# A change to a kernel

A Trainium2 kernel in raw Bass. Each change is traced through the code before it is run; then its result is given, and at the end why.

## The inputs

From the reference program:

~~~python
kernel_name = 'mk_flamingo_gated_d2_seqx_r8_b1e6e2'
~~~

The reference program's inputs, by name, type and shape:

~~~text
x: float32 [4, 256, 256]
ctx_512: float32 [4, 256, 64]
g_xattn: float32 [2]
g_ffn: float32 [2]
L0_xattn_Wq: float32 [64, 64]
L0_xattn_Wk: float32 [64, 64]
L0_xattn_gamma_raw: float32 []
L0_ffn_Wr: float32 [16, 256]
L0_ffn_br: float32 [16]
L0_ffn_W1: float32 [1024, 256]
L0_ffn_W2: float32 [256, 1024]
L1_xattn_Wq: float32 [2048, 256]
L1_xattn_w_kc_q: float32 [16, 128, 192]
L1_xattn_w_kc_kv: float32 [16, 128, 64]
L1_xattn_W_qr: float32 [16, 192, 64]
L1_xattn_W_kr: float32 [16, 64, 64]
L1_xattn_Wo: float32 [256, 2048]
L1_ffn_router_w: float32 [32, 256]
L1_ffn_e_bias: float32 [32]
L1_ffn_W_gate: float32 [32, 256, 128]
L1_ffn_W_up: float32 [32, 256, 128]
L1_ffn_W_down: float32 [32, 128, 256]
L1_ffn_shared_gate: float32 [256, 256]
L1_ffn_shared_up: float32 [256, 256]
L1_ffn_shared_down: float32 [256, 256]
~~~

## The kernel

This version passes the check below. Parts that the changes do not touch are left out, as marked.

~~~python
from contextlib import ExitStack
import concourse.bass as bass
import numpy as np
from concourse import mybir
F32 = mybir.dt.float32
F16 = mybir.dt.float16
ALU = mybir.AluOpType
ACT = mybir.ActivationFunctionType
AX = mybir.AxisListType
P = 128
B, S, D = 4, 256, 256
T = B * S
NT = T // P
KT = D // P
LN_EPS = 1e-5
BIG, NEG = 3.0e38, -3.0e38
DC = 64
TOP_ADJ = int(S * 0.3)
ROUNDS = (TOP_ADJ + 7) // 8
NBLK, BLK, TOP_BLK = 16, 64, 4
# ... lines 21 to 24 left out
CUT = 64
REST = HALF - CUT
QT = 3
E, EI = 32, 128
TOP_E, GROUPS, TOP_G = 4, 8, 3
GE = E // GROUPS
CAP = -(-5 * T // (4 * E))
ROUTE_SCALE = 2.5
EPT = P // CAP
ST_T = -(-E // EPT)
SLOTS = EPT * CAP
# ... lines 36 to 43 left out
        self.std, self.rstd, self.xn = sem(name + "_std"), sem(name + "_rstd"), sem(name + "_xn")
# ... lines 45 to 77 left out
UP = 64.0
UPW = 256.0
# ... lines 80 to 94 left out
        for at, w, cols in ((0, 0, 2 * CUT), (2 * CUT, 1, 2 * REST)):
            pe.transpose(o[:, at:at + cols], g.WQR[u][0:cols, w, :, :].rearrange("q h r -> q (h r)"),
                         g.ident[0:cols, 0:cols])
        mm = pe.transpose(o[:, DQ:DQ + DC], g.WKR[u][:, :, :].rearrange("d h r -> d (h r)"),
                          g.ident[0:DC, 0:DC])
# ... lines 100 to 161 left out
    for part in range(LOADS):
        load_part(sp, g, i, r, u, part)
def stage_first_layer(nc, g, i):
    with ExitStack() as ctx:
        sb = lambda name, shape, dt=F32: ctx.enter_context(nc.sbuf_tensor(name, shape, dt))
        sem = lambda name: ctx.enter_context(nc.semaphore(name))
# ... lines 168 to 173 left out
        SIM, SIG, A, XA = [g.wide[:, u, :].rearrange("p (t s) -> p t s", t=NT) for u in range(4)]
# ... lines 175 to 199 left out
        MK = sb("MK", [P, NT, NBLK], F16)
# ... lines 201 to 231 left out
        with nc.Block() as block:
# ... lines 233 to 263 left out
            def _(pool):
                pool.memset(g.ident[:, :], 0.0).then_inc(id_zero, 1)
                pool.wait_ge(id_zero, 1)
                pool.affine_select(out=g.ident[:, :], in_=g.ident[:, :], compare_op=ALU.not_equal,
                                   fill=1.0, base=0, pattern=[[-1, P]],
                                   channel_multiplier=1).then_inc(id_ok, 1)
# ... lines 270 to 312 left out
            def _(pe):
                def bank(n):
# ... lines 315 to 416 left out
                def result(b, n):
# ... lines 418 to 420 left out
                    for j in range(2):
                        for o in (2 * n, 2 * n + 1):
                            mm = pe.matmul(g.ps[:, YB, D * j:D * j + D], HT[b % 2][:, o, j * P:(j + 1) * P],
                                           W2T[:, o, :], start=(o == 0 and j == 0), stop=(o == HID // P - 1),
                                           skip_group_check=True)
# ... lines 426 to 474 left out
            def _(act):
                def bank(n):
# ... lines 477 to 481 left out
                def projection(h):
                    act.activation(V[:, 512 * h:512 * h + 512], bank(N_V[h])[0:DC, :], ACT.Copy,
                                   scale=1.0 / 16.0).then_inc(emptied, 1)
# ... lines 485 to 509 left out
                for h in range(2):
                    act.activation(g.KH[:, 512 * h:512 * h + 512], bank(N_KV + h), ACT.Copy,
                                   scale=-1.0).then_inc(hi_ok, 1)
                for n in range(3):
                    act.activation(g.shT[:, n, :, :], bank(N_SH + n), ACT.Copy,
                                   scale=UPW if n == 2 else 1.0).then_inc(emptied, 1)
# ... lines 516 to 567 left out
            def _(dve):
                def first(b):
# ... lines 570 to 596 left out
                def second(b):
                    dve.wait_ge(y_ps, b + 1)
                    for j in range(2):
                        t = 2 * b + j
                        dve.scalar_tensor_tensor(out=g.X[:, t, :], in0=g.ps[:, YB, D * j:D * j + D],
                                                 scalar=g.gate[:, 2:3], in1=g.X[:, t, :], op0=ALU.mult,
                                                 op1=ALU.add).then_inc(x2_ok, 1)
                    dve.wait_ge(x2_ok, 2 * b + 2)
                    norm_stats(dve, g, n2, b)
                def rest(b):
# ... lines 607 to 633 left out
                for b in range(B):
                    dve.wait_ge(sim_ok, b + 1)
                    for r in range(ROUNDS):
                        for j in range(2):
                            if r > 0:
                                dve.wait_ge(rep_ok, b * (ROUNDS - 1) * 2 + 2 * (r - 1) + j + 1)
                            src = SIM[:, 2 * b + j, :] if r == 0 else work[:, j, :]
                            dve.max(m8[:, j, r, :], src).then_inc(max_ok, 1)
                        if r < ROUNDS - 1:
                            for j in range(2):
                                dve.wait_ge(max_ok, b * ROUNDS * 2 + 2 * r + j + 1)
                                src = SIM[:, 2 * b + j, :] if r == 0 else work[:, j, :]
# ... lines 646 to 686 left out
def stage_latent_attention(nc, g, i):
    with ExitStack() as ctx:
        sb = lambda name, shape, dt=F32: ctx.enter_context(nc.sbuf_tensor(name, shape, dt))
        sem = lambda name: ctx.enter_context(nc.semaphore(name))
# ... lines 691 to 706 left out
        QA, QP, SC, PTB, CXB, FO = 0, 2, 3, 5, 6, 7
# ... lines 708 to 736 left out
        with nc.Block() as block:
# ... lines 738 to 756 left out
            def _(pe):
# ... lines 758 to 772 left out
                def to_context(q, u, n):
# ... lines 774 to 779 left out
                    for h in range(2):
                        rows = slice(DC * h, DC * h + DC)
# ... lines 782 to 792 left out
                def turn(p, t):
                    pe.wait_ge(norm_ok, 8 * p + (t + 1))
                    pe.wait_ge(t_ok, 8 * p + (t + TOK0))
                    for j in range(4):
                        mm = pe.transpose(g.ps[:, PTB, j * P:(j + 1) * P],
                                          PB[t % 2][:, j // 2, (j % 2) * P:(j % 2 + 1) * P], g.ident[:, :])
                    mm.then_inc(t_ps, 1)
# ... lines 800 to 850 left out
            def _(act):
# ... lines 852 to 867 left out
                def turned(p, t):
                    act.wait_ge(t_ps, 8 * p + (t + 1 + TPS0))
                    act.wait_ge(cx_ps, 4 * p + (t // 2 - 1 + CXPS0))
                    act.activation(PTS[t // 2 % 2][:, :, (t % 2) * P:(t % 2 + 1) * P],
                                   g.ps[:, PTB, :].rearrange("p (j n) -> p j n", j=4),
                                   ACT.Copy).then_inc(t_ok, 1)
                def attended(p, b):
                    act.wait_ge(cx_ps, 4 * p + (b + 1 + CXPS0))
                    act.activation(g.XCH[:, bass.ds(p, 1), S * b:S * b + S], g.ps[:, CXB, 0:S],
                                   ACT.Copy).then_inc(cx_hi, 1)
# ... lines 878 to 904 left out
            def _(pool):
# ... lines 906 to 908 left out
                def summed(q, k):
# ... lines 910 to 912 left out
                    pool.tensor_tensor(RO[:, n, x, :], RO[:, n, x, :], TC[x][:, :], ALU.add).then_inc(sum_ok, 1)
                def normalise(p, t):
                    pool.wait_ge(inv_ok, 8 * p + (t + 1))
                    pool.tensor_tensor(PB[t % 2][:, :, :], PB[t % 2][:, :, :],
                                       inv[:, t % 2, :].unsqueeze(2).broadcast_to([P, 2, S]),
                                       ALU.mult).then_inc(norm_ok, 1)
# ... lines 919 to 930 left out
            def _(dve):
                def rotate(q, k):
# ... lines 933 to 937 left out
                    src = batches(g.ps[:, QA + k % 2, :])
                    dve.tensor_tensor(batches(TS[x][:, :]), src, over(g.sinq), ALU.mult).then_inc(sin_ok, 1)
                    dve.tensor_tensor(batches(TC[x][:, :]), src, over(g.cosq), ALU.mult).then_inc(rope_ok, 1)
# ... lines 941 to 951 left out
                def attended(p, b):
                    dve.wait_ge(cx_hi, 4 * p + (b + 1))
                    cols = slice(S * b, S * b + S)
                    dve.tensor_tensor(g.XCL[:, bass.ds(p, 1), cols], g.ps[:, CXB, 0:S],
                                      g.XCH[:, bass.ds(p, 1), cols], ALU.subtract).then_inc(cx_ok, 1)
                def lowest(p, t):
                    dve.wait_ge(s_ps, 8 * p + (t + 1))
                    dve.tensor_reduce(low[:, t % 2, :], g.ps[:, SC + t % 2, :].rearrange("p (h s) -> p h s", h=2),
                                      AX.X, ALU.min).then_inc(low_ok, 1)
# ... lines 961 to 995 left out
def stage_moe(nc, g, i, out):
    with ExitStack() as ctx:
        sb = lambda name, shape, dt=F32: ctx.enter_context(nc.sbuf_tensor(name, shape, dt))
# ... lines 999 to 1010 stand in the diff
        tp = sb("tp", [P, 4, NT * GROUPS])
        GB = sb("GB", [P, NT, GF + GROUPS])
# ... lines 1013 to 1015 left out
        mz = sb("mz", [P, NT, E])
        MB = sb("MB", [P, NT, EF + E])
        MR = sb("MR", [P, NT, EF + E])
        e8 = sb("e8", [P, NT, 8])
        MK = sb("MKE", [P, NT, E])
        MKb = sb("MKb", [P, NT, E], F16)
        wsel = sb("wsel", [P, NT, E])
        wsum = sb("wsum", [P, 3, NT])
        W = sb("W", [P, NT, E])
# ... lines 1025 to 1066 stand in the diff
        with nc.Block() as block:
# ... lines 1068 to 1084 stand in the diff
                sp.wait_ge(stored, 16 * B)
            @block.gpsimd
# ... lines 1087 to 1103 stand in the diff
                    if t >= 4:
                        pe.wait_ge(g.x_done, NT + t - 3)
                    output_share(pe, g, t, range(PAIRS - 1 if t < 4 else 0, PAIRS)).then_inc(out_ps, 1)
                def turn_normed(q):
                    if q >= 2:
                        pe.wait_ge(xt, q - 1)
                    norm_turn(pe, g, n3, q, g.ps[:, 4 + q % 2, :]).then_inc(xt_ps, 1)
                def shared_rows(n):
                    h, o = shared_steps[n]
                    pe.wait_ge(xt, 2 * h + 2)
                    if n >= 2:
                        pe.wait_ge(hs_ok, n - 1)
                    else:
                        pe.wait_ge(g.x_done, NT + 6 + 2 * n)
                    for w in range(2):
                        for k in range(KT):
                            mm = pe.matmul(g.ps[:, 2 * (n % 2) + w, :], g.shT[:, w, k, o * P:(o + 1) * P],
                                           g.XT[:, k, 512 * h:512 * h + 512], start=(k == 0), stop=(k == KT - 1))
                    mm.then_inc(gu_sh, 1)
# ... lines 1123 to 1126 left out
                def logits(b):
                    pe.wait_ge(xt, b + 1)
                    for t in (2 * b, 2 * b + 1):
                        for k in range(KT):
                            mm = pe.matmul(g.ps[:, 6, t * E:(t + 1) * E], g.XT[:, k, t * P:(t + 1) * P],
                                           g.rwT[:, k, :], start=(k == 0), stop=(k == KT - 1))
# ... lines 1133 to 1141 stand in the diff
                turn_normed(B - 1)
                logits(2)
# ... lines 1144 to 1239 stand in the diff
                        scatter(t, n)
                pe.wait_ge(yl_ok, ST_T)
                for t in range(NT):
                    for n in range(ST_T - 1 if t < 4 else 0, ST_T):
                        mm = scatter(t, n)
                    mm.then_inc(acc_ps, 1)
            @block.scalar
            def _(act):
                def turned_norm(q):
                    act.wait_ge(xt_ps, q + 1)
# ... lines 1250 to 1258 stand in the diff
                        act.wait_ge(hs_ok, n - 1)
                    act.activation(SL[n % 2][:, :], g.ps[:, 2 * (n % 2), :], ACT.Silu).then_inc(sl_ok, 1)
                for q in range(B):
                    norm_root(act, g, n3, q)
# ... lines 1263 to 1266 left out
                act.wait_ge(rl_ps, 1)
                act.activation(SG[:, :, :], g.ps[:, 6, 0:NT * E], ACT.Sigmoid).then_inc(sg_ok, 1)
# ... lines 1269 to 1306 stand in the diff
                def link(ins):
                    nonlocal steps
# ... lines 1309 to 1323 stand in the diff
                                             in1=g.X[:, t, :], op0=ALU.mult, op1=ALU.add).then_inc(g.x_done, 1)
                    if t % 2 == 1:
                        dve.wait_ge(g.x_done, NT + t + 1)
# ... lines 1327 to 1341 stand in the diff
                                       ALU.add))
                four = SBI[:, :, :].rearrange("p t (g a b) -> p (t g) a b", a=2, b=2)
                dve.tensor_tensor(hl[:, 0, :, :], four[:, :, :, 0], four[:, :, :, 1], ALU.max)
                link(dve.tensor_tensor(hl[:, 1, :, :], four[:, :, :, 0], four[:, :, :, 1], ALU.min))
                dve.tensor_tensor(tp[:, 0, :], hl[:, 0, :, 0], hl[:, 0, :, 1], ALU.max)
                dve.tensor_tensor(tp[:, 1, :], hl[:, 0, :, 0], hl[:, 0, :, 1], ALU.min)
                link(dve.tensor_tensor(tp[:, 2, :], hl[:, 1, :, 0], hl[:, 1, :, 1], ALU.max))
                link(dve.tensor_tensor(tp[:, 3, :], tp[:, 1, :], tp[:, 2, :], ALU.max))
                dve.wait_ge(c_fill, 3)
                tg = lambda x: x.rearrange("p (t g) -> p t g", t=NT)
                link(dve.tensor_tensor(GB[:, :, GF:], tg(tp[:, 0, :]), tg(tp[:, 3, :]), ALU.add))
                for t in range(NT):
                    last = dve.max(g8[:, t, :], GB[:, t, :])
# ... lines 1355 to 1369 stand in the diff
                                       gm[:, :, :].unsqueeze(3).broadcast_to([P, NT, GROUPS, GE]), ALU.mult))
                link(dve.tensor_scalar(MB[:, :, EF:], mz[:, :, :], 0.0, None, ALU.add))
                for t in range(NT):
                    last = dve.max(e8[:, t, :], MB[:, t, :])
# ... lines 1374 to 1460 stand in the diff
                        dve.scalar_tensor_tensor(out=g.X[:, t, :], in0=g.ps[:, ACC + b, D * (t % 2):D * (t % 2) + D],
                                                 scalar=fin_gate[:, 0:1], in1=g.X[:, t, :], op0=ALU.mult,
                                                 op1=ALU.add).then_inc(fin_ok, 1)
def store_x(nc, g, out):
    with nc.semaphore("stored") as stored, nc.Block() as block:
        @block.sync
        def _(sp):
            sp.dma_start(out.rearrange("b (t p) d -> p (b t) d", p=P), g.X[:, :, :]).then_inc(stored, 16)
            sp.wait_ge(stored, 16)
def build(nc, i, out, stages=4):
    g = Shared()
    with ExitStack() as ctx:
        sb = lambda name, shape, dt=F32: ctx.enter_context(nc.sbuf_tensor(name, shape, dt))
        sem = lambda name: ctx.enter_context(nc.semaphore(name))
        g.ps = ctx.enter_context(nc.psum_tensor("ps", [P, 8, 512], F32))
        g.X = sb("X", [P, NT, D])
        g.XN = sb("XN", [P, NT, D])
# ... lines 1478 to 1480 left out
        g.ident, g.ident16 = sb("ident", [P, P]), sb("ident16", [P, P], F16)
# ... lines 1482 to 1486 left out
        g.shT = sb("shT", [P, 3, KT, SHARED])
        g.rwT = sb("rwT", [P, KT, E])
        g.d_ropeq = sem("d_ropeq")
        g.x_done = sem("x_done")
        with ExitStack() as middle:
# ... lines 1492 to 1503 left out
            g.d_w = [sem("d_w_even"), sem("d_w_odd")]
# ... lines 1505 to 1515 left out
def rope_tables():
# ... lines 1517 to 1519 left out
        return np.repeat(np.sin(f), 2, axis=-1), np.repeat(np.cos(f), 2, axis=-1)
# ... lines 1521 to 1524 left out
    rows = lambda x: np.ascontiguousarray(x.reshape(2, P, DC).transpose(1, 0, 2))
# ... lines 1526 to 1539 left out
~~~

## The check

Each version is built for the chip and then run in the instruction-level simulator with its race detector on. The run must end, and the outputs must be finite and agree with the reference within bounds. A version can fail by a data race, a semaphore race, a deadlock, NaN or inf, wrong values, a read of memory that it has not written, or a refusal by the build. The simulator fills memory that was never written with NaN and refuses most reads of bytes that still belong to an earlier tile.

## Change 1, to the kernel above

~~~diff
--- before.py
+++ after.py
@@ -999,12 +999,13 @@
         sem = lambda name: ctx.enter_context(nc.semaphore(name))
         RING = 5
         GF, EF = 8 - TOP_G, 8 - TOP_E
-        EP = ST_T * EPT
+        QUART = T // P // 2
+        QCOLS = T // QUART
+        LISTS = CAP // 8
+        ROW = D + E
         eb = sb("eb", [P, E])
-        EG = [sb(f"EG{n}", [P, EPT, KT, EI]) for n in range(RING)]
-        EU = [sb(f"EU{n}", [P, EPT, KT, EI]) for n in range(RING)]
+        EGU = [sb(f"EGU{n}", [P, EPT, KT, 2, EI]) for n in range(RING)]
         ED = [sb(f"ED{n}", [P, EPT, D]) for n in range(RING)]
-        XP = sb("XP", [P, 2, NT, D], F16)
         SG = sb("SG", [P, NT, E])
         SBI = sb("SBI", [P, NT, E])
         hl = sb("hl", [P, 2, NT * GROUPS, 2])
@@ -1025,42 +1026,49 @@
         WR_ = sb("WR_", [P, NT, E])
         out_gate = sb("out_gate", [P, 1])
         fin_gate = sb("fin_gate", [P, 1])
-        WP = sb("WP", [P, NT, 2, EP], F16)
-        place = sb("place", [P, NT, E])
-        ioti = sb("ioti", [P, CAP], mybir.dt.int32)
-        iotf = sb("iotf", [P, CAP])
-        tri = sb("tri", [P, P], F16)
-        ones = sb("ones", [P, P], F16)
-        own = sb("own", [P, EPT])
-        SM = sb("SM", [P, NT, E * CAP], F16)
+        kcoli = sb("kcoli", [P, NT], mybir.dt.int32)
+        kcol = sb("kcol", [P, NT])
+        keys = sb("keys", [P, NT, P], F16)
+        toki = sb("toki", [P, T], mybir.dt.int32)
+        tokf = sb("tokf", [P, T], F16)
+        zero_row = sb("zero_row", [1, ROW])
+        left = sb("left", [P, QCOLS])
+        top = sb("top", [P, CAP])
+        left2 = sb("left2", [E, QUART * CAP])
+        LP = sb("LP", [E, 5 * CAP])
+        PAIRED = E // 2
+        idx = sb("idx", [P, PAIRED], mybir.dt.int32)
+        slot_tok = sb("slot_tok", [P, ST_T])
+        XR = [sb(f"XR{q}", [P, ROW]) for q in range(PAIRED)]
         STT = g.wide[:, :, :].rearrange("p a n -> p (a n)").bitcast(F16)[:, 0:ST_T * T].rearrange(
             "p (n t) -> p n t", n=ST_T)
-        ws = sb("ws", [P, ST_T, 2, EPT])
-        wslot = sb("wslot", [P, ST_T])
-        XG = sb("XG", [P, KT, E * CAP])
+        XG = [sb(f"XG{u}", [P, KT, P]) for u in range(2)]
         SL = [sb(f"SL{u}", [P, 512]) for u in range(2)]
         HS = sb("HS", [P, KT, T])
-        SE = [sb(f"SE{u}", [P, SLOTS]) for u in range(2)]
-        HP = [sb(f"HP{u}", [P, EPT, SLOTS + CAP]) for u in range(2)]
+        SE = [sb(f"SE{u}", [P, EI]) for u in range(2)]
+        HR = [sb(f"HR{u}", [P, EI]) for u in range(2)]
+        HP = sb("HP", [P, 2 * EPT, SLOTS + CAP])
+        rows_dram = nc.dram_tensor("token_rows", [T + 1, ROW], F32).ap()
         YP = sb("YP", [P, ST_T, 2, D], F16)
         count = lambda n: min(EPT, E - EPT * n)
         d_eb, stored, out_ps, gate_ok, xt_ps, xt = map(sem, ["d_eb", "stored", "out_ps", "gate_ok", "xt_ps3", "xt3"])
         n3 = Norm(sem, "n3", 2)
         d_e = [sem(f"d_e{n}") for n in range(RING)]
-        (c_fill, iota_ok, iotf_ok, tri0, tri_ok, own_ok, rl_ps, sg_ok, gu_sh, sl_ok, hs_ok) = map(
-            sem, ["c_fill", "iota_ok", "iotf_ok", "tri0", "tri_ok", "own_ok", "rl_ps",
-                  "sg_ok", "gu_sh", "sl_ok", "hs_ok"])
-        (rt, mk_ok, w_ok, wp_a, wp_b, cnt_ps, place_ok, s_ok, xp_a, xp_b, xg_ps, xg_act, xg_dve, ws_ps,
-         ws_ok) = map(
-            sem, ["rt", "mk_ok2", "w_ok", "wp_a", "wp_b", "cnt_ps", "place_ok", "s_ok", "xp_a", "xp_b",
-                  "xg_ps", "xg_act", "xg_dve", "ws_ps", "ws_ok"])
-        (gu_ps, se_ok, hp_ok, st_ps, st_ok, y_ps, yh_ok, yl_ok, acc_ps, fin_ok, hp0) = map(
-            sem, ["gu_ps", "se_ok", "hp_ok", "st_ps", "st_ok", "y_ps2", "yh_ok", "yl_ok",
+        (c_fill, iota_ok, iotf_ok, keys_ok, zero_ok, rl_ps, sg_ok, gu_sh, sl_ok, hs_ok, d_rows, own_ok) = map(
+            sem, ["c_fill", "iota_ok", "iotf_ok", "keys_ok", "zero_ok", "rl_ps",
+                  "sg_ok", "gu_sh", "sl_ok", "hs_ok", "d_rows", "own_ok"])
+        (rt, mk_ok, w_ok, key_ps, top_ok, list_ps, list_ok, slot_ps, idx_ok, tok_ok, sh_ps, sh_ok) = map(
+            sem, ["rt", "mk_ok2", "w_ok", "key_ps", "top_ok2", "list_ps", "list_ok", "slot_ps", "idx_ok", "tok_ok",
+                  "sh_ps", "sh_ok"])
+        FLIGHT = 4
+        d_g = [sem(f"d_g{q}") for q in range(FLIGHT)]
+        (xt_ps2, xg_ok, gu_ps, se_ok, h_ok, ht_ps, hp_ok, st_ok, y_ps, yh_ok, yl_ok, acc_ps, fin_ok, hp0) = map(
+            sem, ["xt_ps2", "xg_ok", "gu_ps", "se_ok", "h_ok", "ht_ps", "hp_ok", "st_ok", "y_ps2", "yh_ok", "yl_ok",
                   "acc_ps", "fin_ok", "hp0"])
-        chunks = [(0, 11 * CAP), (11 * CAP, 22 * CAP), (22 * CAP, E * CAP)]
-        gathers = [(k, c) for k in range(KT) for c in range(3)]
-        GBANK = [6, 7, 0, 1, 2, 3]
-        GU, Y, STB, ACC, WSB = 0, 2, 6, 4, 5
+        KEYB, LISTB, SLOTB = 6, 0, 1
+        XTB, GU, HTB, Y, SHB, ACC = 0, 2, 4, 6, 4, 0
+        pair_of = lambda n: (EPT * n + count(n) - 1) // 2
+        DOWN_AT = [[n for n in range(ST_T) if pair_of(n) == q - 1] for q in range(PAIRED + 1)]
         TURN_AFTER = (4, 6, 7)
         shared_steps = [(h, o) for h in range(2) for o in range(KT)]
         out_v = out.rearrange("b (t p) d -> p (b t) d", p=P)
@@ -1068,17 +1076,27 @@
             @block.sync
             def _(sp):
                 sp.dma_start(eb[:, :], i["L1_ffn_e_bias"].partition_broadcast(P)).then_inc(d_eb, 16)
-                for n in range(ST_T):
+                def weights(n):
                     c, r = count(n), n % RING
-                    if n >= RING:
-                        sp.wait_ge(y_ps, n - RING + 1)
                     es = slice(EPT * n, EPT * n + c)
-                    sp.dma_start(EG[r][:, 0:c], i["L1_ffn_W_gate"][es].rearrange("e (k p) n -> p e k n", p=P)
-                                 ).then_inc(d_e[r], 16)
-                    sp.dma_start(EU[r][:, 0:c], i["L1_ffn_W_up"][es].rearrange("e (k p) n -> p e k n", p=P)
-                                 ).then_inc(d_e[r], 16)
+                    for w, name in enumerate(("L1_ffn_W_gate", "L1_ffn_W_up")):
+                        sp.dma_start(EGU[r][:, 0:c, :, w, :], i[name][es].rearrange("e (k p) n -> p e k n", p=P)
+                                     ).then_inc(d_e[r], 16)
                     sp.dma_start(ED[r][:, 0:c], i["L1_ffn_W_down"][es].rearrange("e p n -> p e n")
                                  ).then_inc(d_e[r], 16)
+                for n in range(RING):
+                    weights(n)
+                rows_v = rows_dram[0:T, :].rearrange("(t p) d -> p t d", p=P)
+                sp.wait_ge(zero_ok, 1)
+                sp.dma_start(rows_dram[T:T + 1, :], zero_row[:, :]).then_inc(d_rows, 16)
+                for q in range(B):
+                    sp.wait_ge(n3.xn, 2 * q + 2)
+                    sp.dma_start(rows_v[:, 2 * q:2 * q + 2, 0:D], g.XN[:, 2 * q:2 * q + 2, :]).then_inc(d_rows, 16)
+                sp.wait_ge(w_ok, 1)
+                sp.dma_start(rows_v[:, :, D:ROW], W[:, :, :]).then_inc(d_rows, 16)
+                for n in range(RING, ST_T):
+                    sp.wait_ge(y_ps, n - RING + 1)
+                    weights(n)
                 for b in range(B):
                     sp.wait_ge(fin_ok, 2 * b + 2)
                     sp.dma_start(out_v[:, 2 * b:2 * b + 2, :], g.X[:, 2 * b:2 * b + 2, :]).then_inc(stored, 16)
@@ -1087,17 +1105,25 @@
             def _(pool):
                 pool.memset(GB[:, :, 0:GF], BIG).then_inc(c_fill, 1)
                 pool.memset(MB[:, :, 0:EF], BIG).then_inc(c_fill, 1)
-                pool.memset(WP[:, :, :, E:EP], 0.0).then_inc(c_fill, 1)
-                pool.iota(ioti[:, :], [[1, CAP]], base=1, channel_multiplier=0).then_inc(iota_ok, 1)
-                pool.memset(ones[:, :], 1.0).then_inc(tri0, 1)
-                pool.memset(tri[:, :], 1.0).then_inc(tri0, 1)
-                pool.wait_ge(iota_ok, 1)
-                pool.tensor_copy(iotf[:, :], ioti[:, :]).then_inc(iotf_ok, 1)
-                pool.wait_ge(tri0, 2)
-                pool.affine_select(out=tri[:, :], in_=tri[:, :], compare_op=ALU.is_gt, fill=0.0, base=0,
-                                   pattern=[[1, P]], channel_multiplier=-1).then_inc(tri_ok, 1)
-                for u in range(2):
-                    pool.memset(HP[u][:, :, :], 0.0).then_inc(hp0, 1)
+                pool.memset(LP[:, :], 0.0).then_inc(c_fill, 1)
+                pool.memset(zero_row[:, :], 0.0).then_inc(zero_ok, 1)
+                pool.iota(kcoli[:, :], [[-P, NT]], base=T, channel_multiplier=-1).then_inc(iota_ok, 1)
+                pool.iota(toki[:, :], [[1, T]], base=0, channel_multiplier=0).then_inc(iota_ok, 1)
+                pool.wait_ge(iota_ok, 2)
+                pool.tensor_copy(kcol[:, :], kcoli[:, :]).then_inc(iotf_ok, 1)
+                pool.wait_ge(iotf_ok, 1)
+                pool.tensor_tensor(keys[:, :, :], g.ident16[:, :].unsqueeze(1).broadcast_to([P, NT, P]),
+                                   kcol[:, :].unsqueeze(2).broadcast_to([P, NT, P]), ALU.mult).then_inc(keys_ok, 1)
+                pool.tensor_copy(tokf[:, :], toki[:, :]).then_inc(iotf_ok, 1)
+                pool.memset(HP[:, :, :], 0.0).then_inc(hp0, 1)
+                pool.wait_ge(d_rows, 16 * (B + 2))
+                pool.wait_ge(idx_ok, 1)
+                for q in range(PAIRED):
+                    if q >= FLIGHT:
+                        pool.wait_ge(d_g[q % FLIGHT], 16 * (q // FLIGHT))
+                    pool.indirect_dma_start(XR[q][:, :], None, rows_dram[:, :],
+                                            bass.IndirectOffsetOnAxis(ap=idx[:, q:q + 1], axis=0)
+                                            ).then_inc(d_g[q % FLIGHT], 16)
             @block.tensor
             def _(pe):
                 def output(t):
@@ -1133,9 +1159,11 @@
                     return mm
                 def shared_down(t):
                     for k in range(KT):
-                        pe.matmul(acc(t), HS[:, k, t * P:(t + 1) * P], g.shT[:, 2, k, :],
-                                  start=(t % 2 == 0 and k == 0), stop=False, skip_group_check=True)
-                acc = lambda t: g.ps[:, ACC + t // 2, D * (t % 2):D * (t % 2) + D]
+                        mm = pe.matmul(half_bank(SHB, t), HS[:, k, t * P:(t + 1) * P], g.shT[:, 2, k, :],
+                                       start=(k == 0), stop=(k == KT - 1))
+                    if t % 2 == 1:
+                        mm.then_inc(sh_ps, 1)
+                half_bank = lambda first, t: g.ps[:, first + t // 2, D * (t % 2):D * (t % 2) + D]
                 shared_rows(0)
                 logits(0)
                 logits(1)
@@ -1144,96 +1172,100 @@
                 logits(3).then_inc(rl_ps, 1)
                 for n in range(1, 4):
                     shared_rows(n)
-                pe.wait_ge(mk_ok, 2)
-                pe.wait_ge(tri_ok, 1)
+                pe.wait_ge(mk_ok, 1)
+                pe.wait_ge(keys_ok, 1)
                 for t in range(NT):
-                    for m in range(t + 1):
-                        mm = pe.matmul(g.ps[:, 5, t * E:(t + 1) * E], (tri if m == t else ones)[:, :],
-                                       MKb[:, m, :], start=(m == 0), stop=(m == t))
-                mm.then_inc(cnt_ps, 1)
-                pe.wait_ge(place_ok, 1)
-                for t in range(2):
+                    quarter, j = t // 2, t % 2
+                    mm = pe.matmul(g.ps[E * quarter:E * quarter + E, KEYB, j * P:(j + 1) * P], MKb[:, t, :],
+                                   keys[:, t, :], start=True, stop=True)
+                mm.then_inc(key_ps, 1)
+                pe.wait_ge(hs_ok, 2)
+                for t in range(4):
                     shared_down(t)
-                def slot_weights(t):
-                    for n in range(ST_T):
-                        m = CAP * count(n)
-                        mm = pe.matmul(g.ps[0:m, WSB, 2 * EPT * n:2 * EPT * (n + 1)],
-                                       SM[:, t, SLOTS * n:SLOTS * n + m], WP[:, t, :, EPT * n:EPT * n + EPT],
-                                       start=(t == 0 and n == 0), stop=(t == NT - 1), skip_group_check=True)
-                    return mm
+                pe.wait_ge(hs_ok, 3)
+                pe.wait_ge(top_ok, 2 * LISTS - 1)
+                for a in range(QUART):
+                    mm = pe.matmul(g.ps[0:E, LISTB, a * CAP:(a + 1) * CAP], g.ident[:, E * a:E * a + E], top[:, :],
+                                   start=True, stop=True)
+                mm.then_inc(list_ps, 1)
+                pe.wait_ge(list_ok, 2 * LISTS - 1)
+                pe.wait_ge(c_fill, 3)
+                for h in range(2):
+                    pe.matmul(g.ps[DC * h:DC * h + DC, SLOTB, 0:PAIRED], LP[:, 2 * CAP:2 * CAP + DC],
+                              g.ident[0:E, h:h + E:2], start=True, stop=True)
+                for j in range(EPT):
+                    mm = pe.matmul(g.ps[0:SLOTS, SLOTB, PAIRED:PAIRED + ST_T],
+                                   LP[:, (2 - j) * CAP:(2 - j) * CAP + SLOTS],
+                                   g.ident[0:E, j:j + EPT * ST_T:EPT], start=(j == 0), stop=(j == EPT - 1))
+                mm.then_inc(slot_ps, 1)
                 pe.wait_ge(hs_ok, 4)
-                pe.wait_ge(xp_b, B)
-                for t in range(NT):
-                    pe.wait_ge(s_ok, t + 1)
-                    for (k, c), bank in zip(gathers, GBANK):
-                        a, z = chunks[c]
-                        for part in range(2):
-                            mm = pe.matmul(g.ps[:, bank, 0:z - a], XP[:, part, t, k * P:(k + 1) * P],
-                                           SM[:, t, a:z], start=(t == 0 and part == 0),
-                                           stop=(t == NT - 1 and part == 1))
-                    if t == NT - 1:
-                        mm.then_inc(xg_ps, 1)
-                    if t == 4:
-                        pe.wait_ge(wp_b, 1)
-                        pe.wait_ge(c_fill, 3)
-                    if t >= 4:
-                        slot_weights(2 * (t - 4))
-                        mm = slot_weights(2 * (t - 4) + 1)
-                mm.then_inc(ws_ps, 1)
-                def gate_up(n):
-                    r = n % RING
-                    pe.wait_ge(d_e[r], 48 * (n // RING + 1))
-                    if n >= 2:
-                        pe.wait_ge(hp_ok, n - 1)
-                    for j in range(count(n)):
-                        xs = slice((EPT * n + j) * CAP, (EPT * n + j + 1) * CAP)
-                        for w, wt in enumerate((EG[r], EU[r])):
-                            for k in range(KT):
-                                mm = pe.matmul(g.ps[:, GU + n % 2, w * SLOTS + j * CAP:w * SLOTS + (j + 1) * CAP],
-                                               wt[:, j, k, :], XG[:, k, xs], start=(k == 0), stop=(k == KT - 1))
+                for t in range(4, NT):
+                    shared_down(t)
+                def turn_rows(q):
+                    pe.wait_ge(d_g[q % FLIGHT], 16 * (q // FLIGHT + 1))
+                    if q >= 2:
+                        pe.wait_ge(xg_ok, q - 1)
+                    for k in range(KT):
+                        mm = pe.transpose(g.ps[:, XTB + q % 2, k * P:(k + 1) * P], XR[q][:, k * P:(k + 1) * P],
+                                          g.ident[:, :])
+                    mm.then_inc(xt_ps2, 1)
+                def gate_up(q):
+                    pe.wait_ge(xg_ok, q + 1)
+                    if q >= 2:
+                        pe.wait_ge(h_ok, q - 1)
+                    for e in (2 * q, 2 * q + 1):
+                        pe.wait_ge(d_e[e // EPT % RING], 48 * (e // EPT // RING + 1))
+                    for k in range(KT):
+                        for h in range(2):
+                            e = 2 * q + h
+                            mm = pe.matmul(g.ps[DC * h:DC * h + DC, GU + q % 2, 0:2 * EI],
+                                           XG[q % 2][:, k, DC * h:DC * h + DC],
+                                           EGU[e // EPT % RING][:, e % EPT, k, :, :].rearrange("p w n -> p (w n)"),
+                                           start=(k == 0), stop=(k == KT - 1))
                     mm.then_inc(gu_ps, 1)
-                def turn(n):
-                    m = CAP * count(n)
-                    if n >= 2:
-                        pe.wait_ge(st_ok, n - 1)
-                    o = g.ps[0:m, STB + n % 2, :].bitcast(F16)
-                    for t in range(NT):
-                        mm = pe.transpose(o[:, t * P:(t + 1) * P], SM[:, t, SLOTS * n:SLOTS * n + m],
-                                          g.ident16[:, :])
-                    mm.then_inc(st_ps, 1)
+                def turn_hidden(q):
+                    pe.wait_ge(h_ok, q + 1)
+                    if q >= 2:
+                        pe.wait_ge(hp_ok, q - 1)
+                    else:
+                        pe.wait_ge(sh_ok, q + 1)
+                    pe.transpose(g.ps[:, HTB + q % 2, 0:P], HR[q % 2][:, :], g.ident[:, :]).then_inc(ht_ps, 1)
                 def down(n):
                     m = CAP * count(n)
-                    pe.wait_ge(hp_ok, n + 1)
+                    pe.wait_ge(hp_ok, pair_of(n) + 1)
                     if n >= 2:
                         pe.wait_ge(yl_ok, n - 1)
-                    flat = HP[n % 2][:, :, :].rearrange("p j w -> p (j w)")
+                    else:
+                        pe.wait_ge(sh_ok, n + 3)
+                    flat = HP[:, :, :].rearrange("p j w -> p (j w)")
                     for j in range(count(n)):
-                        mm = pe.matmul(g.ps[0:m, Y + n % 2, 0:D], flat[:, SLOTS * j:SLOTS * j + m],
+                        at = EPT * (n % 2) * (SLOTS + CAP) + SLOTS * j
+                        mm = pe.matmul(g.ps[0:m, Y + n % 2, 0:D], flat[:, at:at + m],
                                        ED[n % RING][:, j, :], start=(j == 0), stop=(j == count(n) - 1))
                     mm.then_inc(y_ps, 1)
-                pe.wait_ge(xg_act, 1)
-                turn(0)
-                pe.wait_ge(xg_dve, 1)
-                turn(1)
-                pe.wait_ge(xg_act, 3)
-                pe.wait_ge(xg_dve, 3)
-                for n in range(ST_T):
-                    gate_up(n)
-                    if n + 2 < ST_T:
-                        turn(n + 2)
-                    if n >= 1:
-                        down(n - 1)
-                pe.wait_ge(st_ok, ST_T)
-                pe.wait_ge(ws_ok, 1)
-                for t in range(2, NT):
-                    shared_down(t)
-                down(ST_T - 1)
+                turn_rows(0)
+                turn_rows(1)
+                gate_up(0)
+                for q in range(PAIRED):
+                    if q + 2 < PAIRED:
+                        turn_rows(q + 2)
+                    if q + 1 < PAIRED:
+                        gate_up(q + 1)
+                    turn_hidden(q)
+                    for n in DOWN_AT[q]:
+                        down(n)
+                for n in DOWN_AT[PAIRED]:
+                    down(n)
+                acc = lambda t: half_bank(ACC, t)
                 def scatter(t, n):
                     m = CAP * count(n)
                     for part in range(2):
-                        mm = pe.matmul(acc(t), STT[0:m, n, t * P:(t + 1) * P], YP[0:m, n, part, :], start=False,
+                        mm = pe.matmul(acc(t), STT[0:m, n, t * P:(t + 1) * P], YP[0:m, n, part, :],
+                                       start=(t % 2 == 0 and n == 0 and part == 0),
                                        stop=(n == ST_T - 1 and part == 1), skip_group_check=True)
                     return mm
+                pe.wait_ge(st_ok, ST_T)
+                pe.wait_ge(h_ok, PAIRED)
                 pe.wait_ge(yl_ok, ST_T - 1)
                 for t in range(4):
                     for n in range(ST_T - 1):
@@ -1250,9 +1282,6 @@
                     act.activation(g.XT[:, :, S * q:S * q + S],
                                    g.ps[:, 4 + q % 2, :].rearrange("p (k s) -> p k s", k=KT),
                                    ACT.Copy).then_inc(xt, 1)
-                    act.wait_ge(n3.xn, 2 * q + 2)
-                    act.activation(XP[:, 0, 2 * q:2 * q + 2, :], g.XN[:, 2 * q:2 * q + 2, :], ACT.Copy,
-                                   scale=UP).then_inc(xp_a, 1)
                 def shared_gate(n):
                     act.wait_ge(gu_sh, n + 1)
                     if n >= 2:
@@ -1269,38 +1298,33 @@
                 shared_gate(1)
                 shared_gate(2)
                 shared_gate(3)
-                act.wait_ge(w_ok, 1)
-                act.activation(WP[:, :, 0, 0:E], W[:, :, :], ACT.Copy, scale=UPW).then_inc(wp_a, 1)
-                act.wait_ge(xg_ps, 1)
-                for n, ((k, c), bank) in enumerate(zip(gathers, GBANK)):
-                    if n % 2 == 0:
-                        a, z = chunks[c]
-                        act.activation(XG[:, k, a:z], g.ps[:, bank, 0:z - a], ACT.Copy,
-                                       scale=1.0 / UP).then_inc(xg_act, 1)
+                def rows_turned(q):
+                    act.wait_ge(xt_ps2, q + 1)
+                    if q >= 2:
+                        act.wait_ge(gu_ps, q - 1)
+                    act.activation(XG[q % 2][:, :, :], g.ps[:, XTB + q % 2, 0:D].rearrange("p (k s) -> p k s", k=KT),
+                                   ACT.Copy).then_inc(xg_ok, 1)
+                def gated(q):
+                    act.wait_ge(gu_ps, q + 1)
+                    if q >= 2:
+                        act.wait_ge(h_ok, q - 1)
+                    act.activation(SE[q % 2][:, :], g.ps[:, GU + q % 2, 0:EI], ACT.Silu).then_inc(se_ok, 1)
                 def results(n):
                     m = CAP * count(n)
                     act.wait_ge(y_ps, n + 1)
-                    if n == 0:
-                        act.wait_ge(ws_ok, 1)
-                    act.activation(YP[0:m, n, 0, :], g.ps[0:m, Y + n % 2, 0:D], ACT.Copy,
-                                   scale=wslot[0:m, n:n + 1]).then_inc(yh_ok, 1)
-                def turned(n):
-                    m = CAP * count(n)
-                    act.wait_ge(st_ps, n + 1)
-                    act.wait_ge(st_ok, n)
-                    act.activation(STT[0:m, n, :], g.ps[0:m, STB, :].bitcast(F16), ACT.Copy).then_inc(st_ok, 1)
-                turned(0)
-                for n in range(ST_T):
-                    m = CAP * count(n)
-                    act.wait_ge(gu_ps, n + 1)
-                    if n >= 2:
-                        act.wait_ge(hp_ok, n - 1)
-                    act.activation(SE[n % 2][:, 0:m], g.ps[:, GU + n % 2, 0:m], ACT.Silu).then_inc(se_ok, 1)
-                    if n >= 1:
-                        results(n - 1)
-                    if n % 2 == 0 and n + 2 < ST_T:
-                        turned(n + 2)
-                results(ST_T - 1)
+                    act.activation(YP[0:m, n, 0, :], g.ps[0:m, Y + n % 2, 0:D], ACT.Copy).then_inc(yh_ok, 1)
+                rows_turned(0)
+                rows_turned(1)
+                for q in range(PAIRED):
+                    gated(q)
+                    if q + 2 < PAIRED:
+                        rows_turned(q + 2)
+                    if q >= 1:
+                        for n in DOWN_AT[q - 1]:
+                            results(n)
+                for q in (PAIRED - 1, PAIRED):
+                    for n in DOWN_AT[q]:
+                        results(n)
             @block.vector
             def _(dve):
                 steps = 0
@@ -1309,15 +1333,8 @@
                     steps += 1
                     ins.then_inc(rt, 1)
                     dve.wait_ge(rt, steps)
-                id3 = g.ident[:, 0:SLOTS].rearrange("p (j c) -> p j c", j=EPT)
-                dve.tensor_reduce(own[:, :], id3, AX.X, ALU.add).then_inc(own_ok, 1)
                 link(dve.tensor_scalar(fin_gate[:, :], g.gate[:, 3:4], 1.0 / UPW, None, ALU.mult))
                 link(dve.tensor_scalar(out_gate[:, :], g.gate[:, 1:2], 1.0 / UP, None, ALU.mult))
-                def second_part(q):
-                    t = slice(2 * q, 2 * q + 2)
-                    dve.wait_ge(xp_a, q + 1)
-                    dve.scalar_tensor_tensor(out=XP[:, 1, t, :], in0=g.XN[:, t, :], scalar=UP, in1=XP[:, 0, t, :],
-                                             op0=ALU.mult, op1=ALU.subtract).then_inc(xp_b, 1)
                 for t in range(NT):
                     dve.wait_ge(out_ps, t + 1)
                     dve.scalar_tensor_tensor(out=g.X[:, t, :], in0=g.ps[:, OUT_BANKS[t % 4], 0:D], scalar=out_gate[:, 0:1],
@@ -1327,15 +1344,12 @@
                         norm_stats(dve, g, n3, t // 2)
                         norm_inverse(dve, g, n3, t // 2)
                         norm_apply(dve, g, n3, t // 2)
-                    elif t >= 4:
-                        second_part(t // 2 - 2)
                 def shared(n):
                     h, o = shared_steps[n]
                     dve.wait_ge(sl_ok, n + 1)
                     dve.tensor_tensor(HS[:, o, 512 * h:512 * h + 512], SL[n % 2][:, :],
                                       g.ps[:, 2 * (n % 2) + 1, :], ALU.mult).then_inc(hs_ok, 1)
                 shared(0)
-                second_part(B - 2)
                 dve.wait_ge(d_eb, 16)
                 dve.wait_ge(sg_ok, 1)
                 link(dve.tensor_tensor(SBI[:, :, :], SG[:, :, :], eb[:, :].unsqueeze(1).broadcast_to([P, NT, E]),
@@ -1355,15 +1369,14 @@
                     if t < NT - 1:
                         last.then_inc(own_ok, 1)
                 link(last)
-                dve.wait_ge(own_ok, NT)
+                dve.wait_ge(own_ok, NT - 1)
                 for t in range(NT):
                     last = dve.match_replace(GR[:, t, :], g8[:, t, :], GB[:, t, :], NEG)
                     if t < NT - 1:
                         last.then_inc(own_ok, 1)
                 link(last)
-                dve.wait_ge(own_ok, 2 * NT - 1)
+                dve.wait_ge(own_ok, 2 * NT - 2)
                 link(dve.tensor_tensor(gm[:, :, :], GB[:, :, GF:], GR[:, :, GF:], ALU.not_equal))
-                second_part(B - 1)
                 shared(1)
                 sp4 = lambda x: x.rearrange("p t (g a) -> p t g a", a=GE)
                 link(dve.tensor_tensor(sp4(mz[:, :, :]), sp4(SBI[:, :, :]),
@@ -1374,87 +1387,98 @@
                     if t < NT - 1:
                         last.then_inc(own_ok, 1)
                 link(last)
-                dve.wait_ge(own_ok, 3 * NT - 2)
+                dve.wait_ge(own_ok, 3 * NT - 3)
                 for t in range(NT):
                     last = dve.match_replace(MR[:, t, :], e8[:, t, :], MB[:, t, :], NEG)
                     if t < NT - 1:
                         last.then_inc(own_ok, 1)
                 link(last)
-                dve.wait_ge(own_ok, 4 * NT - 3)
+                dve.wait_ge(own_ok, 4 * NT - 4)
                 dve.tensor_tensor(MKb[:, :, :], MB[:, :, EF:], MR[:, :, EF:], ALU.not_equal).then_inc(mk_ok, 1)
                 dve.tensor_tensor(MK[:, :, :], MB[:, :, EF:], MR[:, :, EF:], ALU.not_equal).then_inc(mk_ok, 1)
+                shared(2)
+                dve.wait_ge(key_ps, 1)
+                def longest(out, first, rest, done):
+                    n = 0
+                    for r in range(LISTS):
+                        src = first if r == 0 else rest
+                        dve.max(out[:, 8 * r:8 * r + 8], src).then_inc(done, 1)
+                        n += 1
+                        if r < LISTS - 1:
+                            dve.wait_ge(done, n)
+                            dve.match_replace(rest, out[:, 8 * r:8 * r + 8], src, 0.0).then_inc(done, 1)
+                            n += 1
+                            dve.wait_ge(done, n)
+                longest(top[:, :], g.ps[:, KEYB, 0:QCOLS], left[:, :], top_ok)
                 dve.wait_ge(mk_ok, 2)
-                shared(2)
-                dve.wait_ge(cnt_ps, 1)
-                dve.scalar_tensor_tensor(out=place[:, :, :],
-                                         in0=g.ps[:, 5, 0:NT * E].rearrange("p (t e) -> p t e", t=NT),
-                                         scalar=1.0, in1=MK[:, :, :], op0=ALU.add,
-                                         op1=ALU.mult).then_inc(place_ok, 1)
-                dve.wait_ge(place_ok, 1)
-                dve.wait_ge(iotf_ok, 1)
-                def one_hot(t):
-                    dve.tensor_tensor(SM[:, t, :].rearrange("p (e c) -> p e c", c=CAP),
-                                      place[:, t, :].unsqueeze(2).broadcast_to([P, E, CAP]),
-                                      iotf[:, :].unsqueeze(1).broadcast_to([P, E, CAP]),
-                                      ALU.is_equal).then_inc(s_ok, 1)
-                one_hot(0)
-                shared(3)
-                for t in range(1, 4):
-                    one_hot(t)
                 link(dve.tensor_tensor(wsel[:, :, :], SG[:, :, :], MK[:, :, :], ALU.mult))
                 link(dve.tensor_reduce(wsum[:, 0, :], wsel[:, :, :], AX.X, ALU.add))
                 link(dve.tensor_scalar(wsum[:, 1, :], wsum[:, 0, :], 1e-20, None, ALU.add))
                 link(dve.reciprocal(wsum[:, 2, :], wsum[:, 1, :]))
                 link(dve.tensor_tensor(WR_[:, :, :], wsel[:, :, :],
                                        wsum[:, 2, :].unsqueeze(2).broadcast_to([P, NT, E]), ALU.mult))
-                dve.tensor_scalar(W[:, :, :], WR_[:, :, :], ROUTE_SCALE, None, ALU.mult).then_inc(w_ok, 1)
-                one_hot(4)
-                dve.wait_ge(w_ok, 1)
-                dve.wait_ge(wp_a, 1)
-                dve.scalar_tensor_tensor(out=WP[:, :, 1, 0:E], in0=W[:, :, :], scalar=UPW, in1=WP[:, :, 0, 0:E],
-                                         op0=ALU.mult, op1=ALU.subtract).then_inc(wp_b, 1)
-                for t in range(5, NT):
-                    one_hot(t)
-                dve.wait_ge(xg_ps, 1)
-                for n, ((k, c), bank) in enumerate(zip(gathers, GBANK)):
-                    if n % 2 == 1:
-                        a, z = chunks[c]
-                        dve.tensor_scalar(XG[:, k, a:z], g.ps[:, bank, 0:z - a], 1.0 / UP, None,
-                                          ALU.mult).then_inc(xg_dve, 1)
-                dve.wait_ge(ws_ps, 1)
-                link(dve.tensor_tensor(ws[0:SLOTS].rearrange("p n a j -> p (n a) j"),
-                                       g.ps[0:SLOTS, WSB, 0:2 * EPT * ST_T].rearrange("p (n j) -> p n j", j=EPT),
-                                       own[0:SLOTS, :].unsqueeze(1).broadcast_to([SLOTS, 2 * ST_T, EPT]), ALU.mult))
-                dve.tensor_reduce(wslot[0:SLOTS, :], ws[0:SLOTS].rearrange("p n a j -> p n (a j)"), AX.X,
-                                  ALU.add).then_inc(ws_ok, 1)
+                dve.tensor_scalar(W[:, :, :], WR_[:, :, :], ROUTE_SCALE * UPW, None, ALU.mult).then_inc(w_ok, 1)
+                dve.wait_ge(list_ps, 1)
+                dve.wait_ge(c_fill, 3)
+                longest(LP[:, 2 * CAP:3 * CAP], g.ps[0:E, LISTB, 0:QUART * CAP], left2[:, :], list_ok)
+                shared(3)
+                dve.wait_ge(slot_ps, 1)
+                dve.tensor_scalar(idx[:, :], g.ps[:, SLOTB, 0:PAIRED], -1.0, float(T), ALU.mult,
+                                  ALU.add).then_inc(idx_ok, 1)
+                dve.tensor_scalar(slot_tok[0:SLOTS, :], g.ps[0:SLOTS, SLOTB, PAIRED:PAIRED + ST_T], -1.0, float(T),
+                                  ALU.mult, ALU.add).then_inc(tok_ok, 1)
+                for b in range(B):
+                    dve.wait_ge(sh_ps, b + 1)
+                    dve.scalar_tensor_tensor(out=g.X[:, 2 * b:2 * b + 2, :],
+                                             in0=g.ps[:, SHB + b, :].rearrange("p (t d) -> p t d", t=2),
+                                             scalar=fin_gate[:, 0:1], in1=g.X[:, 2 * b:2 * b + 2, :], op0=ALU.mult,
+                                             op1=ALU.add).then_inc(sh_ok, 1)
+                dve.wait_ge(tok_ok, 1)
+                dve.wait_ge(iotf_ok, 2)
+                def placed(n):
+                    m = CAP * count(n)
+                    dve.tensor_scalar(STT[0:m, n, :], tokf[0:m, :], slot_tok[0:m, n:n + 1], None,
+                                      ALU.is_equal).then_inc(st_ok, 1)
+                def hidden(q):
+                    dve.wait_ge(d_g[q % FLIGHT], 16 * (q // FLIGHT + 1))
+                    dve.wait_ge(se_ok, q + 1)
+                    if q >= 2:
+                        dve.wait_ge(ht_ps, q - 1)
+                    for h in range(2):
+                        rows = slice(DC * h, DC * h + DC)
+                        ins = dve.scalar_tensor_tensor(out=HR[q % 2][rows, :], in0=SE[q % 2][rows, :],
+                                                       scalar=XR[q][rows, D + 2 * q + h:D + 2 * q + h + 1],
+                                                       in1=g.ps[rows, GU + q % 2, EI:2 * EI], op0=ALU.mult,
+                                                       op1=ALU.mult)
+                    ins.then_inc(h_ok, 1)
+                def hidden_turned(q):
+                    e = 2 * q
+                    dve.wait_ge(ht_ps, q + 1)
+                    used = (e + 1) // EPT - 1
+                    if used >= 1:
+                        dve.wait_ge(y_ps, used)
+                    at = e % (2 * EPT)
+                    dve.tensor_copy(HP[:, at:at + 2, 0:CAP],
+                                    g.ps[:, HTB + q % 2, 0:P].rearrange("p (h s) -> p h s", h=2)[:, :, 0:CAP]
+                                    ).then_inc(hp_ok, 1)
                 def second(n):
                     m = CAP * count(n)
                     dve.wait_ge(yh_ok, n + 1)
-                    dve.scalar_tensor_tensor(out=YP[0:m, n, 1, :], in0=g.ps[0:m, Y + n % 2, 0:D],
-                                             scalar=wslot[0:m, n:n + 1], in1=YP[0:m, n, 0, :], op0=ALU.mult,
-                                             op1=ALU.subtract).then_inc(yl_ok, 1)
-                def turned(n):
-                    m = CAP * count(n)
-                    dve.wait_ge(st_ps, n + 1)
-                    dve.wait_ge(st_ok, n)
-                    dve.tensor_copy(STT[0:m, n, :], g.ps[0:m, STB + 1, :].bitcast(F16)).then_inc(st_ok, 1)
-                turned(1)
-                dve.wait_ge(hp0, 2)
-                for n in range(ST_T):
-                    m = CAP * count(n)
-                    dve.wait_ge(se_ok, n + 1)
-                    if n >= 2:
-                        dve.wait_ge(y_ps, n - 1)
-                    c = count(n)
-                    dve.tensor_tensor(HP[n % 2][:, 0:c, 0:CAP],
-                                      SE[n % 2][:, 0:m].rearrange("p (j w) -> p j w", j=c),
-                                      g.ps[:, GU + n % 2, SLOTS:SLOTS + m].rearrange("p (j w) -> p j w", j=c),
-                                      ALU.mult).then_inc(hp_ok, 1)
-                    if n >= 1:
-                        second(n - 1)
-                    if n % 2 == 1 and n + 2 < ST_T:
-                        turned(n + 2)
-                second(ST_T - 1)
+                    dve.tensor_tensor(YP[0:m, n, 1, :], g.ps[0:m, Y + n % 2, 0:D], YP[0:m, n, 0, :],
+                                      ALU.subtract).then_inc(yl_ok, 1)
+                dve.wait_ge(hp0, 1)
+                for q in range(PAIRED):
+                    hidden(q)
+                    if q >= 1:
+                        hidden_turned(q - 1)
+                        for n in DOWN_AT[q - 1]:
+                            second(n)
+                    if q < ST_T:
+                        placed(q)
+                hidden_turned(PAIRED - 1)
+                for q in (PAIRED - 1, PAIRED):
+                    for n in DOWN_AT[q]:
+                        second(n)
                 for b in range(B):
                     dve.wait_ge(acc_ps, 2 * b + 2)
                     for t in (2 * b, 2 * b + 1):
~~~

### Trace

1. Inventory, in diff order.
 - Buffers: XP, WP, SM, place, tri, ones, ws and wslot go. EGU, keys, tokf, top, LP, idx, slot_tok, XR (16 tiles), HR, one HP of 6 blocks and DRAM `token_rows` come.
 - Banks: KEYB 6, LISTB 0, SLOTB 1, XTB 0-1, GU 2-3, HTB 4-5, Y 6-7, SHB 4-7, ACC 0-3.
 - SP: weights 0..4, row stores on d_rows, the remaining weights.
 - Pool: keys, token iota, 16 gathers on d_g[0..3].
 - PE: key, list, slot, row turn, gate/up, hidden turn, down, scatter.
 - ACT: rows_turned, gated, results. DVE: longest, idx, slot_tok, shared add, hidden, hidden_turned, second, placed; own_ok counts drop by one.

2. Sizes: CAP = 40, EPT = 3, ST_T = 11, SLOTS = 120, QUART = 4, QCOLS = 256, LISTS = 5, ROW = 288, PAIRED = 16. The removed buffers without the weights sum to about 46.9 KB per partition. The new ones come to about 38.5 KB (XR 18,432, toki 4,096, HP 3,840). EGU is 30,720 bytes, as EG plus EU were. Space shrinks.

3. Does the key selection choose the right tokens? kcol is `base=T`, minus 128t, minus p, so key = 1024 - token, at most 1024 and exact in F16. The key matmul puts tokens 256a..256a+255 on partitions 32a+e of bank 6. `start=True` for j=1 clears bits and leaves j=0's data. The top 40 per quarter, then the top 40 of 160, are the 40 earliest tokens. Zeros pad the list.

4. Counts in `longest`: 5 max and 4 replace give 9, and `2 * LISTS - 1` is 9. own_ok: 7, 14, 21, 28 against `NT - 1`, `2 * NT - 2`, `3 * NT - 3`, `4 * NT - 4`. The removed `own` reduction explains the shift. c_fill still reaches 3, with LP as the third fill.

5. Slot matmuls: h=0 uses `LP[:, 80:144]` with ident columns 0,2,..30; h=1 uses 1,3,..31. Rows 64h+s hold key s for s < 40, else 0, so idx = 1024 there, the zero row of `[T + 1, ROW]`. For slot_tok, j = 0,1,2 shift the list to rows 0, 40, 80. At j=2 column 32 of `ident[0:E]` is zero, a harmless pad for the missing expert. j=0's start leaves columns 0:16 as data, and nothing accumulates there later.

6. DRAM rows: d_rows gets 16 for zero_row, 4 x 16 for XN and 16 for W, that is 96 = `16 * (B + 2)`. Pool waits for the full 96 before any gather. XR has one tile per q, so no tile is reused; d_g[q % 4] waits use 16 * (q // 4 + 1), and pool waits for the previous gather of that semaphore before issuing the next.

7. HP indexing: expert e sits at e % 6; down(n) starts at 480 * (n % 2) + 120j, so expert 3n+j lands at rows 40j. hidden_turned(3), e=6, waits y_ps 1 = down(0); hidden_turned(4), e=8, waits 2, covering experts 2 and 3; hidden_turned(15), e=30, waits 9 = down(8). These are the right consumers.

8. Could the interleaving deadlock? pair_of runs 1,2,4,5,7,8,10,11,13,14,15. At PE q=2, down(0) needs hp_ok 2, from DVE's q=2 after hidden(2), whose gate_up(2) PE issued at q=1. gate_up(7) needs weights 5, hence down(0), already issued at q=2. gate_up(15) at q=14 needs d_e[0] of 144, hence down(5), issued at q=9. down(10) needs hp_ok 16 and yl_ok 9; second(8) is at DVE q=15, and hidden_turned(15) precedes second(9). No cycle shows.

9. Weight scaling: W carries ROUTE_SCALE * UPW, and XR column D+2q+h is the factor for the row's expert. fin_gate divides by UPW for both the shared and routed parts. STT compares tokf 0..1023 with slot_tok, and 1024 matches nothing. Values agree.

10. Bank handovers, bank by bank. Bank 6, key to shared_down(4): PE has passed top_ok 9 and list_ok 9. Bank 0, list to turn_rows(0): list_ok 9 was waited. Banks 2-3: `pe.wait_ge(hs_ok, 4)`. Banks 4-5 to HTB: `pe.wait_ge(sh_ok, q + 1)`. Banks 6-7 to Y: `pe.wait_ge(sh_ok, n + 3)`. Scatter banks 0-3: h_ok 16, with xg_ok 16 inside gate_up(15).

11. Bank 1, slot to turn_rows(1). Two DVE instructions read it: `idx` from columns 0:16, signalled by idx_ok, then `slot_tok` from `g.ps[0:SLOTS, SLOTB, PAIRED:PAIRED + ST_T]`, columns 16:27, signalled by tok_ok. PE later transposes into `g.ps[:, XTB + q % 2, k * P:(k + 1) * P]`; for q=1, k=0 that is bank 1, columns 0:128. What orders that write after the slot_tok read?

12. PE waits between slot_ps and turn_rows(1): hs_ok 4, d_g[0] 16, d_g[1] 16. The xg_ok wait is skipped since q < 2. hs_ok 4 comes from shared(3), which DVE issues before slot_tok. d_g[1] comes from pool's gather 1, behind d_rows 96 and idx_ok 1. d_rows rests on W and XN, both earlier. idx_ok fires on completion of the `idx` instruction, and slot_tok follows it on the queue.

13. Is there a transitive path from slot_tok? tok_ok is waited only by DVE. sh_ok, the next DVE signal, is first waited by PE in turn_hidden(0), after turn_rows(0), turn_rows(1) and gate_up(0). Pool, SP and ACT wait on no DVE signal issued after slot_tok before that point. No path exists. The gather's latency probably keeps the two apart in time, but latency is no wait. The Trainium skill's PSUM page says to guard PSUM by semaphore per bank and quadrant; here even the columns overlap.

14. Remaining places. hidden issues two instructions and signals on the second; the code's unsignalled `hl` and `tp` writes followed by a linked one rely on the same DVE order. SE, HR and XG reuse is held by h_ok, ht_ps and gu_ps. The DVE operands start in the same quadrants. The final X update is behind acc_ps, which PE reaches after its sh_ok waits.

15. Weighing: arithmetic, counts, space and ordering close everywhere except bank 1, where DVE's slot_tok read and PE's turn_rows(1) write share bytes with no wait between them. A detector that follows semaphores should report it on any schedule; one that only sees overlap in time might miss it. The forecast is a data race.

Verdict before the run: it fails with a data race (chance of passing: 27 in 100).

### Result

The version failed with a data race.

~~~text
PsumBankConflict: PSUM bank conflict (core 0): PE WRITE(ps) and the earlier DVE READ(ps) both use PSUM bank 1, partitions 0-31, and nothing orders them: the earlier instruction is DVE instruction #718 and engine PE is only synchronized with DVE instructions through #717.
Prior Instruction I-5402 : DVE TensorScalarPtr out=[dt.float32@slot_tok_set:[[11, 120], [1, 11]]] in=[dt.float32@ps_set+528:[[4096, 120], [1, 11]], -1, 1024] op0=AluOpType.mult reverse0=False op1=AluOpType.add reverse1=False apply_transpose=False is_tensor_scalar_addr=False is_scalar_tensor_tensor=False is_tensor_tensor_scan=False negate_second_output=False  update:S[tok_ok]++1
Current Instruction I-4591 :  PE Matmult wait:S[d_g1]>=16 out=[dt.float32@ps_set+512:[[4096, 128], [1, 128]]] in=[dt.float32@ident_set:[[128, 128], [1, 128]], dt.float32@XR1_set:[[288, 128], [1, 128]]] start_tensor_calc=True stop_tensor_calc=True is_transpose=True tile_size=(128, 128) tile_position=(0, 0) 
~~~

## Trying a fix

Steps 11 to 13 found this. The prior DVE read at `ps_set+528` is `slot_tok`, instruction #718, signalling `tok_ok`; the PE transpose at `ps_set+512` waits only `d_g1`, which reaches #717, `idx`. A repair must make PE wait for `tok_ok` before `turn_rows(1)`.

~~~diff
--- before.py
+++ after.py
@@ -1245,4 +1245,5 @@
                     mm.then_inc(y_ps, 1)
                 turn_rows(0)
+                pe.wait_ge(tok_ok, 1)
                 turn_rows(1)
                 gate_up(0)
~~~

`tok_ok` rises when the last DVE read of bank 1 completes, so the first transpose into that bank follows it. That read needs only `slot_ps`, which PE has already signalled, so the wait closes no cycle, and no count or buffer changes. The other bank handovers printed carry waits that cover their last readers. What remains is a second fault hidden behind the first, in the gathers, the left-out lines or the precision; passing is likely. Chance of passing: 83 in 100.

The patched version passed the check.

The run confirms that the wait on `tok_ok` clears the conflict and that nothing was hidden behind it in the check; the patched version was not run on a chip. It cures the fault. "must make PE wait for `tok_ok`" is too strong: with `slot_tok` issued before `idx`, the existing path through `idx_ok` and the gather would cover both reads. "the last DVE read of bank 1" is false: the final `g.X` update reads it through `ACC`.

## Why change 1 failed

The Trainium skill's PSUM page gives the rule: accesses by two engines to one bank and quadrant need a semaphore between them. Before the change, PE waited for `ws_ok`, signalled after DVE's read of the slot weights, before it wrote their bank again.

A chip is exposed too: the page reports a collision error and wrong data when two engines meet in one bank and quadrant, and an early transpose would overwrite the slot tokens. The gather's latency makes an overlap unlikely in time, but nothing forbids it.

The trace in hindsight. Steps 11 to 13 decided it: the two DVE reads of bank 1, PE's waits before `turn_rows(1)`, and the absence of a path from `tok_ok` to PE. The message agrees with all three.

Step 2's figure for the new buffers besides `EGU` holds on a recount: `XR` 18,432, `toki` 4,096, `HP` 3,840, `zero_row` 1,152, `keys` and `tokf` 2,048 each, `XG` 2,048, `SE` and `HR` together 2,048, `left` 1,024, `LP` 800, `left2` 640 and `top` 160 make 38,336 bytes. `kcoli`, `kcol`, `idx` and `slot_tok` add 172.

The patched version's pass bears out steps 8 and 9 on deadlock and values, for the inputs of the check.

To carry over. When a PSUM bank passes from one engine to another, list every access, read or write, that the earlier engine makes to the same bank and quadrants, and check that the waits of the later engine reach the last one. A wait chained through the first reader's semaphore, here `idx_ok` and the gather, does not cover a second read issued after it.
